# A change to a kernel

A Trainium2 kernel in raw Bass. Each change is traced through the code before it is run; then its result is given, and at the end why.

## The inputs

From the reference program:

~~~python
kernel_name = 'mk_macaron_d1_jaxref_r8_ae3ad2'
~~~

The reference program's inputs, by name, type and shape:

~~~text
L0_attn_x: float32 [4, 1024, 256]
L0_attn_Wq_sem: float32 [128, 256]
L0_attn_Wk_sem: float32 [128, 256]
L0_attn_Wq_geo: float32 [128, 256]
L0_attn_Wk_geo: float32 [128, 256]
L0_attn_Wv: float32 [256, 256]
L0_attn_Wo: float32 [256, 256]
L0_ffn_proj1: float32 [1024, 256]
L0_ffn_proj1_bias: float32 [1024]
L0_ffn_proj2: float32 [256, 1024]
L0_ffn_proj2_bias: float32 [256]
L0_ffn_gate_w: float32 [256, 8]
~~~

## The kernel

This version passes the check below. Parts that the changes do not touch are left out, as marked.

~~~python
from contextlib import ExitStack
import numpy as np
import concourse.bass as bass
from concourse import mybir
F32 = mybir.dt.float32
F32R = mybir.dt.float32r
BF16 = mybir.dt.bfloat16
ALU = mybir.AluOpType
ACT = mybir.ActivationFunctionType
AX = mybir.AxisListType
P = 128
B, S, D, HID, H = 4, 1024, 256, 1024, 16
DQ, DV = 16, 16
CH = 512
NCH = B * S // CH
CPB = S // CH
TT = CH // P
KT = D // P
MT = HID // P
GH = 4
HG = H // GH
NG = B * HG
QT = S // P
NPART = 3
Q_BLOCKS = (0, 0, 1, 1, 0, 2)
K_BLOCKS = (0, 1, 0, 1, 2, 0)
NB = len(Q_BLOCKS)
ROWS = NB * DQ
ROWS_M = ROWS + NPART
VW = 32
EPS = 1e-5
SCALE = 0.25
NEG = -3.0e38
RING = 3
PASSES = ((0, 0), (1, 0), (0, 1))
UNITS = [(c, j) for c in range(2) for j in range(4 * (c + 1))]
NU = len(UNITS)
def unit_span(c, j):
    q0 = max(CH * c, P * j)
    return q0, CH * (c + 1) - q0
DIAG = [u for u, (c, j) in enumerate(UNITS) if unit_span(c, j)[0] == P * j]
def score_items():
    items = []
    for i in range(QT):
        for part, k0 in enumerate(range(0, P * (i + 1), CH)):
            w = min(CH, P * (i + 1) - k0)
            per = min(GH, CH // w)
            items += [(i, part, tuple(range(h, h + per)), k0, w) for h in range(0, GH, per)]
    return items
ITEMS = score_items()
NI = len(ITEMS)
FIRST_HALF = sum(i < 4 for i, *_ in ITEMS)
STREAM = [("T1", 0)] + [("S", k) for k in range(FIRST_HALF + 4)] + [("T0", 0)] \
    + [("S", k) for k in range(FIRST_HALF + 4, NI)]
NS = len(STREAM)
def spread_stream():
    widths = [unit_span(*unit)[1] for unit in UNITS]
    columns = []
    for u, w in enumerate(widths):
        masks = 2 * P if u in DIAG else 0
        columns += [2 * w + masks, 2 * w + masks, 5 * widths[u - 1]]
    total, done, steps, x = sum(columns), 0, [], 0
    for c in columns:
        done += c
        end = max(x, round(NS * done / total))
        steps.append(range(x, end))
        x = end
    assert x == NS
    return steps
STEPS = spread_stream()
def wait(eng, sem, value):
    if not isinstance(value, int) or value > 0:
        eng.wait_ge(sem, value)
def hold(eng, sem, value, passed):
    if not isinstance(value, int) or value > 0:
        eng.wait_ge(sem, value)
        eng.sem_inc(passed, 1)
def macaron(nc, x, w1t, w2t, wqkt, wvt, wot, b1, b2, cos, sin, out):
    ctx = ExitStack()
    with ctx:
        sem = lambda name: ctx.enter_context(nc.semaphore(name))
        sb = lambda c, name, shape, dt=F32: c.enter_context(nc.sbuf_tensor(name, shape, dt))
        ps = lambda c, name, shape, dt=F32: c.enter_context(nc.psum_tensor(name, shape, dt))
        q_parts_d = nc.dram_tensor("q_parts_d", (B, NPART, H * DQ, S), BF16).ap()
        k_parts_d = nc.dram_tensor("k_parts_d", (B, NPART, H * DQ, S), BF16).ap()
        o_d = nc.dram_tensor("o_d", (NG * GH * VW, S), F32).ap()
# ... lines 87 to 93 left out
        ident = sb(ctx, "ident", [P, P])
# ... lines 95 to 109 left out
def mm3(nc, out, w, acts, w_last, k, nk):
    for n, (pw, pa) in enumerate(PASSES):
        last = nc.tensor.matmul(out, w(pw), acts(pa), start=(k == 0 and n == 0),
                                stop=(k == nk - 1 and n == len(PASSES) - 1))
    return last
def phase_a(nc, ctx, sb, ps, weights, small, x, x1, v_all, w1, w2, wqk, wv, b1_sb, hb2, ident, neg_half, cos_sb, sin_sb,
            q_parts_d, k_parts_d):
    sem = lambda name: ctx.enter_context(nc.semaphore(name))
# ... lines 118 to 123 left out
    NGB = 4
# ... lines 125 to 144 left out
    base_ready, hid_done, gelu_done, h_hi, h_lo = (sem(n) for n in ("base_ready", "hid_done", "gelu_done", "h_hi", "h_lo"))
# ... lines 146 to 149 left out
    dve_passed, pool_passed = sem("a_dve_passed"), sem("a_pool_passed")
# ... lines 151 to 155 left out
    @block.sync
    def _(sp):
        def load(t):
            wait(sp, xn_ready[0], TT * t)
            wait(sp, base_ready, TT * t)
            sp.dma_start(x_in[:], x_v[bass.ds(t, 1)].rearrange("o p a d -> (o p) a d")).then_inc(x_loaded, 16)
        def store(s):
            for i in range(4):
                dst = (q_parts_d, k_parts_d)[i // 2].rearrange("b n (c j) q -> b j c n q", j=4)
                sp.wait_ge(part2, 4 * s + i + 1)
                for jj in range(2):
                    d = dst[bass.ds(s // CPB, 1), 2 * (i % 2) + jj, :, :, bass.ds((s % CPB) * CH, CH)]
                    sp.dma_start(d.rearrange("o c n q -> (o c) n q"),
                                 parts[64 * jj:64 * jj + 64, i]).then_inc(stored[i], 16)
        for i in range(4):
            sp.sem_inc(stored[i], 32)
        load(0)
        for n, (src, _, _, _) in enumerate(weights):
            sp.dma_start(stage[n][:], src.rearrange("(k p) n -> p k n", p=P)).then_inc(w_loaded[n], 16)
            if n == 0:
                for dst, src in small:
                    sp.dma_start(dst, src).then_inc(small_loaded, 16)
        load(1)
        with sp.Fori(1, NCH - 1) as t:
            load(t + 1)
            store(t - 1)
        store(NCH - 2)
        store(NCH - 1)
        for i in range(4):
            sp.wait_ge(stored[i], 32 * (NCH + 1))
    @block.gpsimd
    def _(pool):
        def rstd_of(n, t):
            hold(pool, mean_ready[n], TT * (t + 1), pool_passed)
            nc.gpsimd.tensor_scalar(rstd[:, n], mv[:, n, :, 1], EPS, None, ALU.add).then_inc(ve_ready[n], 1)
            pool.wait_ge(ve_ready[n], t + 1)
            nc.gpsimd.tensor_tensor(rstd[:, n], rstd[:, n], neg_half[:], ALU.pow).then_inc(rstd_ready[n], 1)
        def residual_base(t):
            hold(pool, x_loaded, 16 * (t + 1), pool_passed)
            for a in range(TT):
                nc.gpsimd.tensor_tensor(x1[:, bass.ds(TT * t + a, 1), :].rearrange("p o d -> p (o d)"),
                                        x_in[:, a], hb2[:], ALU.add).then_inc(base_ready, 1)
        nc.gpsimd.memset(ident[:], 0.0).then_inc(consts, 1)
        nc.gpsimd.memset(neg_half[:], -0.5).then_inc(consts, 1)
        pool.wait_ge(consts, 2)
        nc.gpsimd.affine_select(out=ident[:], in_=ident[:], compare_op=ALU.not_equal, fill=1.0,
                                base=0, pattern=[[-1, P]], channel_multiplier=1).then_inc(consts, 1)
        rstd_of(0, 0)
        pool.wait_ge(hb2_ready, 1)
        residual_base(0)
        rstd_of(0, 1)
        residual_base(1)
        rstd_of(1, 0)
        with pool.Fori(1, NCH - 1) as t:
            rstd_of(0, t + 1)
            residual_base(t + 1)
            rstd_of(1, t)
        rstd_of(1, NCH - 1)
    @block.scalar
    def _(act):
        def hidden(t, m):
            act.wait_ge(hid_done, MT * t + m + 1)
            wait(act, h_lo, MT * t + m + 1 - NGB)
            nc.scalar.activation(g[:, m % NGB], hid_ps[:, m % 2], ACT.Gelu, bias=b1_sb[:, m:m + 1]).then_inc(gelu_done, 1)
        def upper(t, m):
            act.wait_ge(gelu_done, MT * t + m + 1)
            nc.scalar.activation(h[:, 0, m], g[:, m % NGB], ACT.Copy).then_inc(h_hi, 1)
        def gelus(t, ms):
            for m in ms:
                hidden(t, m)
                if m > ms[0]:
                    upper(t, m - 1)
            upper(t, ms[-1])
        def xt_upper(n, t):
            for k in range(KT):
                act.wait_ge(xt_ps_ready[n], KT * t + k + 1)
                nc.scalar.activation(xt[n][:, 0, k], tr_ps[:, k], ACT.Copy).then_inc(xt_hi[n], 1)
# ... lines 233 to 250 left out
        def body(t, first=False, last=False):
            gelus(t, range(0, MT // 2))
            if not first:
                xt_upper(1, t - 1)
            gelus(t, range(MT // 2, MT))
            if not last:
                xt_upper(0, t + 1)
            if not first:
                qkv_parts(t - 1)
        def weight_upper(n):
            act.wait_ge(w_loaded[n], 16)
            nc.scalar.activation(weights[n][1][:, 0], stage[n][:], ACT.Copy).then_inc(w_hi, 1)
        act.sem_inc(v_evac, 2)
        act.wait_ge(small_loaded, 16 * len(small))
        nc.scalar.activation(hb2[:], hb2[:], ACT.Copy, scale=0.5).then_inc(hb2_ready, 1)
        weight_upper(0)
        xt_upper(0, 0)
        for n in range(1, len(weights)):
            weight_upper(n)
        act.wait_ge(w_lo, 2)
        body(0, first=True)
        with act.Fori(1, NCH - 1) as t:
# ... lines 273 to 277 left out
    def _(dve):
        def src_of(n, t, a):
            return x_in[:, a] if n == 0 else x1[:, bass.ds(TT * t + a, 1), :].rearrange("p o d -> p (o d)")
# ... lines 281 to 291 left out
        def ln_apply(n, t):
            if n == 0:
                wait(dve, xt_ps_ready[1], KT * (t - 1))
            else:
                dve.wait_ge(xt_ps_ready[0], KT * (t + 2) if not isinstance(t, int) else KT * min(t + 2, NCH))
            dve.wait_ge(rstd_ready[n], t + 1)
            for a in range(TT):
                nc.vector.tensor_scalar(xn[:, a], src_of(n, t, a), mv[:, n, a, 0:1], rstd[:, n, a:a + 1],
                                        ALU.subtract, ALU.mult).then_inc(xn_ready[n], 1)
        def h_lower(t, ms):
            for m in ms:
                dve.wait_ge(h_hi, MT * t + m + 1)
                nc.vector.tensor_tensor(h[:, 1, m], g[:, m % NGB], h[:, 0, m].bitcast(F32),
                                        ALU.subtract).then_inc(h_lo, 1)
        def xt_lower(n, t):
            for k in range(KT):
                dve.wait_ge(xt_hi[n], KT * t + k + 1)
                nc.vector.tensor_tensor(xt[n][:, 1, k], tr_ps[:, k], xt[n][:, 0, k].bitcast(F32),
                                        ALU.subtract).then_inc(xt_lo[n], 1)
        def part_two(s, i):
            dve.wait_ge(part1, 4 * s + i + 1)
            nc.vector.tensor_tensor(parts[:, i, 2], res[:, i % 2], parts[:, i, 1],
                                    ALU.subtract).then_inc(part2, 1)
        def qkv_parts(s):
            for i in range(4):
# ... lines 317 to 329 left out
                if i >= 2:
                    dve.wait_ge(part2, 4 * s + i - 1)
                nc.vector.tensor_tensor(res[:, i % 2], src, parts[:, i, 0], ALU.subtract).then_inc(res_ready, 1)
                if i:
                    part_two(s, i - 1)
# ... lines 335 to 343 left out
        def body(t, first=False, last=False):
            h_lower(t, range(0, MT // 2))
            if not last:
                ln_stats(0, t + 1)
            if not first:
                xt_lower(1, t - 1)
            if not last:
                ln_apply(0, t + 1)
            h_lower(t, range(MT // 2, MT))
            if not last:
                xt_lower(0, t + 1)
            if not first:
                qkv_parts(t - 1)
            residual(t)
            ln_stats(1, t)
            ln_apply(1, t)
        def weight_lower(n):
            dve.wait_ge(w_hi, n + 1)
            nc.vector.tensor_tensor(weights[n][1][:, 1], stage[n][:], weights[n][1][:, 0].bitcast(F32),
                                    ALU.subtract).then_inc(w_lo, 1)
        ln_stats(0, 0)
        ln_apply(0, 0)
        weight_lower(0)
        xt_lower(0, 0)
        for n in range(1, len(weights)):
            weight_lower(n)
        dve.wait_ge(w_lo, len(weights))
        dve.wait_ge(small_loaded, 16 * len(small))
        body(0, first=True)
        with dve.Fori(1, NCH - 1) as t:
# ... lines 374 to 378 left out
    def _(pe):
        def transposes(n, t):
            pe.wait_ge(xn_ready[n], TT * (t + 1))
            if n == 0:
                wait(pe, xt_lo[1], KT * (t - 1))
            else:
                wait(pe, xt_lo[0], KT * (t + 2) if not isinstance(t, int) else KT * min(t + 2, NCH))
            for k in range(KT):
                for a in range(TT):
                    last = nc.tensor.transpose(tr_ps[:, k, P * a:P * (a + 1)], xn[:, a, P * k:P * (k + 1)], ident[:])
                last.then_inc(xt_ps_ready[n], 1)
        def ffn_up(t, ms):
            pe.wait_ge(xt_lo[0], KT * (t + 1))
            for m in ms:
                wait(pe, gelu_done, MT * t + m - 1)
                for k in range(KT):
                    last = mm3(nc, hid_ps[:, m % 2], lambda p: w1[:, p, k, P * m:P * (m + 1)],
                               lambda p: xt[0][:, p, k], None, k, KT)
                last.then_inc(hid_done, 1)
        def ffn_down(t, a):
            if a == 0:
                if isinstance(t, int) and t == 0:
                    pe.wait_ge(w_lo, len(weights))
                pe.wait_ge(h_lo, MT * (t + 1))
                wait(pe, x1_ready, TT * t)
            for k in range(MT):
                last = mm3(nc, y_ps[:, a // 2, (a % 2) * D:(a % 2 + 1) * D],
                           lambda p: h[:, p, k, P * a:P * (a + 1)], lambda p: w2[:, p, k], None, k, MT)
            last.then_inc(y_done, 1)
        def qk(s, m):
            if m == 0:
                pe.wait_ge(xt_lo[1], KT * (s + 1))
            if m < 2:
# ... lines 412 to 427 left out
        def body(t, first=False, last=False):
            ffn_up(t, range(0, MT // 2))
            if not first:
                transposes(1, t - 1)
            ffn_up(t, range(MT // 2, MT))
            if not last:
                transposes(0, t + 1)
            for a in range(TT):
                if not first:
                    if a == 0:
                        qk(t - 1, 0)
                        qk(t - 1, 1)
                    elif a < 3:
                        qk(t - 1, a + 1)
                    else:
                        values(t - 1, 0)
                ffn_down(t, a)
            if not first:
                values(t - 1, 1)
# ... lines 447 to 458 left out
def phase_b(nc, ctx, sb, ps, v_all, ident, q_parts_d, k_parts_d, o_d):
    sem = lambda name: ctx.enter_context(nc.semaphore(name))
    q_st = [sb(ctx, f"q_st{n}", [P, 2, GH, CH], BF16) for n in range(RING)]
    k_st = [sb(ctx, f"k_st{n}", [P, GH, S], BF16) for n in range(RING)]
    va = [sb(ctx, f"va{n}", [P, QT, GH, VW]) for n in range(RING)]
    probs = [sb(ctx, f"probs{n}", [P, GH, CH]) for n in range(RING)]
    ident_bf = sb(ctx, "ident_bf", [P, P], BF16)
    mask_bf = sb(ctx, "mask_bf", [P, P], BF16)
    mask_t_bf = sb(ctx, "mask_t_bf", [P, P], BF16)
    nmax = [sb(ctx, f"nmax{n}", [P, GH, 4]) for n in range(2)]
    pmax = sb(ctx, "pmax", [P, GH, 4, 2])
    n_row = [sb(ctx, f"n_row{n}", [GH * 4, P]) for n in range(2)]
    n_res = [sb(ctx, f"n_res{n}", [GH * 4, P]) for n in range(2)]
    n_part = [sb(ctx, f"n_part{n}", [GH * 4, NPART, P], BF16) for n in range(2)]
    o_sb = [sb(ctx, f"o_sb{n}", [P, CH]) for n in range(2)]
    st_ps = [ps(ctx, f"st_ps{n}", [P, 2, CH]) for n in range(2)]
    s_ps = ps(ctx, "s_ps", [P, 2, CH])
    pv_ps = ps(ctx, "pv_ps", [P, 2, CH])
    loaded = [sem(f"stack_loaded{n}") for n in range(RING)]
    consts, ones_rows, va_ready = sem("b_consts"), sem("ones_rows"), sem("va_ready")
    s_done, max_done, nmax1_ready = sem("s_done"), sem("max_done"), sem("nmax1_ready")
    nt_done, n_row_ready, split_step = sem("nt_done"), sem("n_row_ready"), sem("split_step")
    m_rows = [sem(f"m_rows{n}") for n in range(2)]
    st_done, exp_done, pv_done = (sem(n) for n in ("st_done", "exp_done", "pv_done"))
    o_ready, pool_passed = sem("o_ready"), sem("b_pool_passed")
    o_stored = [sem(f"o_stored{n}") for n in range(2)]
    NCONST = 6 + RING
    PER_LOAD = 16 * 3 * NB
# ... lines 487 to 491 left out
    def groups(eng, body):
        body(0, 0)
        with eng.Fori(0, (NG - 1) // RING - 1) as i:
            for r in range(1, RING + 1):
                body(RING * i + r, r % RING)
        for g in range(NG - RING, NG):
            body(g, g % RING)
    def is_last(g):
        return isinstance(g, int) and g == NG - 1
    @block.sync
    def _(sp):
        def load(g, r):
            for n in range(NB):
                rows = slice(DQ * n, DQ * (n + 1))
                src = ks_v[bass.ds(g // HG, 1), K_BLOCKS[n], bass.ds(g % HG, 1)]
                sp.dma_start(k_st[r][rows], src.rearrange("o e r h q -> (o e r) h q")).then_inc(loaded[r], 16)
                for half in range(2):
                    src = qs_v[bass.ds(g // HG, 1), Q_BLOCKS[n], bass.ds(g % HG, 1), :, :, CH * half:CH * (half + 1)]
                    sp.dma_start(q_st[r][rows, half], src.rearrange("o e r h q -> (o e r) h q")).then_inc(loaded[r], 16)
        def max_rows(half, g, r):
            sp.wait_ge(split_step, 4 * (2 * g + half) + 4)
            for part in range(NPART):
                sp.dma_start(q_st[r][ROWS + part:ROWS + part + 1, half].rearrange("p h q -> p (h q)"),
                             n_part[half][:, part, :]).then_inc(m_rows[half], 16)
        def store(c, g):
            sp.wait_ge(o_ready, 2 * g + c + 1)
            sp.dma_start(o_v[bass.ds(g, 1), :, CH * c:CH * (c + 1)].rearrange("o p q -> (o p) q"),
                         o_sb[c][:]).then_inc(o_stored[c], 16)
        def body(g, r):
            max_rows(1, g, r)
            if not isinstance(g, int) or g + 2 < NG:
                sp.wait_ge(st_done, 2 * NU * g + 1)
                load(g + 2, (r + 2) % RING)
            if not isinstance(g, int) or g + 1 < NG:
                max_rows(0, g + 1, (r + 1) % RING)
            store(0, g)
            store(1, g)
        load(0, 0)
        load(1, 1)
        max_rows(0, 0, 0)
        groups(sp, body)
        for c in range(2):
            sp.wait_ge(o_stored[c], 16 * NG)
    @block.gpsimd
    def _(pool):
        nc.gpsimd.memset(ident_bf[:], 0.0).then_inc(consts, 1)
        nc.gpsimd.memset(mask_bf[:], 0.0).then_inc(consts, 1)
        nc.gpsimd.memset(mask_t_bf[:], 0.0).then_inc(consts, 1)
        for r in range(RING):
            nc.gpsimd.memset(va[r][:, :, :, DV:VW], 1.0).then_inc(consts, 1)
        pool.wait_ge(consts, 3)
        nc.gpsimd.affine_select(out=mask_t_bf[:], in_=mask_t_bf[:], compare_op=ALU.is_ge, fill=NEG, base=0,
                                pattern=[[1, P]], channel_multiplier=-1).then_inc(consts, 1)
        nc.gpsimd.affine_select(out=ident_bf[:], in_=ident_bf[:], compare_op=ALU.not_equal, fill=1.0, base=0,
                                pattern=[[-1, P]], channel_multiplier=1).then_inc(consts, 1)
        nc.gpsimd.affine_select(out=mask_bf[:], in_=mask_bf[:], compare_op=ALU.is_ge, fill=NEG, base=0,
                                pattern=[[-1, P]], channel_multiplier=1).then_inc(consts, 1)
        def values(g, r):
            nc.gpsimd.tensor_copy(va[r][:, :, :, 0:DV],
                                  v_v[:, bass.ds(g, 1), :, :].rearrange("p o j (h d) -> p (o j) h d", h=GH)
                                  ).then_inc(va_ready, 1)
        def split(half, g):
            k = 2 * g + half
            hold(pool, n_row_ready, k + 1, pool_passed)
            nc.gpsimd.tensor_copy(n_part[half][:, 0], n_row[half][:]).then_inc(split_step, 1)
            pool.wait_ge(split_step, 4 * k + 1)
            nc.gpsimd.tensor_tensor(n_res[half][:], n_row[half][:], n_part[half][:, 0], ALU.subtract).then_inc(split_step, 1)
            hold(pool, split_step, 4 * k + 2, pool_passed)
            nc.gpsimd.tensor_copy(n_part[half][:, 1], n_res[half][:]).then_inc(split_step, 1)
            pool.wait_ge(split_step, 4 * k + 3)
            nc.gpsimd.tensor_tensor(n_part[half][:, 2], n_res[half][:], n_part[half][:, 1], ALU.subtract).then_inc(split_step, 1)
        def body(g, r):
            split(1, g)
            if not is_last(g):
                values(g + 1, (r + 1) % RING)
                split(0, g + 1)
        values(0, 0)
        split(0, 0)
        groups(pool, body)
    @block.vector
    def _(dve):
        for r in range(RING):
            nc.vector.memset(k_st[r][ROWS:ROWS_M], 1.0).then_inc(ones_rows, 1)
        def maxima(g, k):
            i, part, heads, _, w = ITEMS[k]
            dve.wait_ge(s_done, NI * g + k + 1)
            slot = (1 + STREAM[1:].index(("S", k))) % 2
            src = s_ps[:, slot, 0:w * len(heads)].rearrange("p (h k) -> p h k", k=w)
            h0, h1 = heads[0], heads[-1] + 1
            if i < 4:
                nc.vector.tensor_reduce(nmax[0][:, h0:h1, i], src, axis=AX.X, op=ALU.max, negate=True).then_inc(max_done, 1)
            else:
                nc.vector.tensor_reduce(pmax[:, h0:h1, i - 4, part], src, axis=AX.X, op=ALU.max).then_inc(max_done, 1)
        def all_maxima(g):
            for k in range(NI):
                maxima(g, k)
            dve.wait_ge(max_done, NI * (g + 1))
            nc.vector.tensor_reduce(nmax[1][:], pmax[:], axis=AX.X, op=ALU.max, negate=True).then_inc(nmax1_ready, 1)
        def body(g, r):
            if not is_last(g):
                all_maxima(g + 1)
        all_maxima(0)
        groups(dve, body)
    @block.scalar
    def _(act):
        def row(half, g):
            k = 2 * g + half
            x = STREAM.index((f"T{half}", 0))
            act.wait_ge(nt_done, k + 1)
            nc.scalar.activation(n_row[half][:], s_ps[0:GH * 4, x % 2, 0:P], ACT.Copy).then_inc(n_row_ready, 1)
        def exps(g, u):
            _, w = unit_span(*UNITS[u])
            for hp in range(2):
                act.wait_ge(st_done, 2 * (NU * g + u) + hp + 1)
                if hp == 0:
                    wait(act, pv_done, NU * g + u - RING + 1)
                nc.scalar.activation(probs[u % RING][:, 2 * hp:2 * hp + 2, 0:w], st_ps[hp][:, :, 0:w], ACT.Exp,
                                     scale=SCALE).then_inc(exp_done, 1)
                if (u, hp) == T_AT[1]:
                    row(1, g)
                if (u, hp) == T_AT[0] and not is_last(g):
                    row(0, g + 1)
        def evacuate(c, g):
            last_unit = 3 if c == 0 else NU - 1
            act.wait_ge(pv_done, NU * g + last_unit + 1)
            wait(act, o_stored[c], 16 * g)
            nc.scalar.activation(o_sb[c][:], pv_ps[:, c], ACT.Copy).then_inc(o_ready, 1)
        def body(g, r):
            for u in range(NU):
                exps(g, u)
                if u == 5:
                    evacuate(0, g)
                if u == 1 and not (isinstance(g, int) and g == 0):
                    evacuate(1, g - 1)
            if is_last(g):
                evacuate(1, g)
        row(0, 0)
        groups(act, body)
    @block.tensor
    def _(pe):
        def slot_free(g, x):
            y = x - 2
            g, y = (g, y) if y >= 0 else (g - 1, y + NS)
            kind, k = STREAM[y]
            if isinstance(g, int) and (g < 0 or (g == 0 and y == 0)):
                return
            if kind == "S":
                pe.wait_ge(max_done, NI * g + k + 1)
            elif kind == "T0":
                pe.wait_ge(n_row_ready, 2 * g + 1)
            else:
                pe.wait_ge(n_row_ready, 2 * (g - 1) + 2)
        def stream(g, x, r):
            kind, k = STREAM[x]
            slot_free(g, x)
            if kind == "S":
                _, _, heads, k0, w = ITEMS[k]
                i = ITEMS[k][0]
                for n, hd in enumerate(heads):
                    o = s_ps[:, x % 2, n * w:(n + 1) * w]
                    diagonal = k0 + w == P * (i + 1)
                    last = nc.tensor.matmul(o, q_st[r][0:ROWS, i // 4, hd, P * (i % 4):P * (i % 4 + 1)],
                                            k_st[r][0:ROWS, hd, k0:k0 + w], start=True, stop=not diagonal)
                    if diagonal:
                        last = nc.tensor.matmul(o[:, w - P:w], ident_bf[:], mask_bf[:], start=False, stop=True)
                last.then_inc(s_done, 1)
                return
            if kind == "T0":
                pe.wait_ge(max_done, NI * g + FIRST_HALF)
            else:
                pe.wait_ge(nmax1_ready, g)
            nc.tensor.matmul(s_ps[0:GH * 4, x % 2, 0:P], nmax[int(kind[1])][:].rearrange("p h t -> p (h t)"),
                             ident[:], start=True, stop=True).then_inc(nt_done, 1)
        def scores(g, u, hp, r):
            c, j = UNITS[u]
            q0, w = unit_span(c, j)
            if j == 0 and hp == 0:
                pe.wait_ge(m_rows[c], 16 * NPART * (g + 1))
            wait(pe, exp_done, 2 * (NU * g + u) + hp - 1)
            for n in range(2):
                hd = 2 * hp + n
                last = nc.tensor.matmul(st_ps[hp][:, n, 0:w], k_st[r][0:ROWS_M, hd, P * j:P * (j + 1)],
                                        q_st[r][0:ROWS_M, c, hd, q0 - CH * c:q0 - CH * c + w],
                                        start=True, stop=u not in DIAG)
                if u in DIAG:
                    last = nc.tensor.matmul(st_ps[hp][:, n, 0:P], ident_bf[:], mask_t_bf[:], start=False, stop=True)
            last.then_inc(st_done, 1)
        def sums(g, u, r):
            c, j = UNITS[u]
            q0, w = unit_span(c, j)
            pe.wait_ge(exp_done, 2 * (NU * g + u) + 2)
            if j == 0:
                wait(pe, o_ready, 2 * g + c - 1)
                if c == 0:
                    pe.wait_ge(va_ready, g + 1)
            for hd in range(GH):
                last = nc.tensor.matmul(pv_ps[VW * hd:VW * (hd + 1), c, q0 - CH * c:q0 - CH * c + w],
                                        va[r][:, j, hd, :], probs[u % RING][:, hd, 0:w],
                                        start=j == 0, stop=j == 4 * (c + 1) - 1)
            last.then_inc(pv_done, 1)
        def body(g, r):
            nxt = (r + 1) % RING
            def stream_step(u, n):
                for x in STEPS[3 * u + n]:
                    if x == 1 and not is_last(g):
                        pe.wait_ge(loaded[nxt], PER_LOAD * ((g + 1) // RING + 1))
                    if not is_last(g) or x == 0:
                        stream(g + 1, x, nxt)
            for u in range(NU):
                scores(g, u, 0, r)
                stream_step(u, 0)
                scores(g, u, 1, r)
                stream_step(u, 1)
                if u:
                    sums(g, u - 1, r)
                elif not (isinstance(g, int) and g == 0):
                    sums(g - 1, NU - 1, (r - 1) % RING)
                stream_step(u, 2)
            if is_last(g):
                sums(g, NU - 1, r)
        pe.wait_ge(consts, NCONST)
        pe.wait_ge(ones_rows, RING)
        pe.wait_ge(loaded[0], PER_LOAD)
        for x in range(1, NS):
            stream(0, x, 0)
        groups(pe, body)
T_AT = {n: next((k // 3, min(k % 3, 1)) for k in range(3 * NU) if STREAM.index((f"T{n}", 0)) in STEPS[k])
        for n in range(2)}
def phase_c(nc, ctx, sb, ps, x1, w1, w2, wo, b1_sb, hb2, ident, neg_half, o_d, out):
    sem = lambda name: ctx.enter_context(nc.semaphore(name))
    num = sb(ctx, "num", [P, KT, CH])
# ... lines 723 to 732 left out
    NGB = 4
# ... lines 734 to 745 left out
    hid_done, gelu_done, h_hi, h_lo = (sem(n) for n in ("c_hid_done", "c_gelu_done", "c_h_hi", "c_h_lo"))
    y_done, y_ready, y_stored = sem("c_y_done"), sem("c_y_ready"), sem("c_y_stored")
    dve_passed, pool_passed = sem("c_dve_passed"), sem("c_pool_passed")
# ... lines 749 to 751 left out
    @block.sync
    def _(sp):
        def load(t):
            wait(sp, att_ready, t)
            for k in range(KT):
                for s, dst in ((0, num), (1, den)):
                    src = o_v[bass.ds(t // CPB, 1), k, s, :, :, bass.ds((t % CPB) * CH, CH)]
                    sp.dma_start(dst[:, k, :], src.rearrange("o e r q -> (o e) r q")).then_inc(o_loaded, 16)
        def store(t):
            sp.wait_ge(y_ready, TT * (t + 1))
            sp.dma_start(out_v[bass.ds(t, 1)].rearrange("o p a d -> (o p) a d"), y[:]).then_inc(y_stored, 16)
        load(0)
        load(1)
        load(2)
        store(0)
        with sp.Fori(1, NCH - 2) as t:
            load(t + 2)
            store(t)
        store(NCH - 2)
        store(NCH - 1)
        sp.wait_ge(y_stored, 16 * NCH)
    @block.gpsimd
    def _(pool):
        def norm(t):
            hold(pool, mean_ready, TT * (t + 1), pool_passed)
            nc.gpsimd.tensor_scalar(ve[:], mv[:, :, 1], EPS, None, ALU.add).then_inc(ve_ready, 1)
            pool.wait_ge(ve_ready, t + 1)
            nc.gpsimd.tensor_tensor(rstd[:], ve[:], neg_half[:], ALU.pow).then_inc(rstd_ready, 1)
        def residual_base(t):
            hold(pool, xn_ready, TT * (t + 1), pool_passed)
            for a in range(TT):
                place = x1[:, bass.ds(TT * t + a, 1), :].rearrange("p o d -> p (o d)")
                nc.gpsimd.tensor_tensor(place, place, hb2[:], ALU.add).then_inc(base_ready, 1)
        norm(0)
        residual_base(0)
        norm(1)
        residual_base(1)
        with pool.Fori(1, NCH - 1) as t:
            norm(t + 1)
            residual_base(t + 1)
    @block.scalar
    def _(act):
        def hidden(t, m):
            act.wait_ge(hid_done, MT * t + m + 1)
            wait(act, h_lo, MT * t + m + 1 - NGB)
            nc.scalar.activation(g[:, m % NGB], hid_ps[:, m % 2], ACT.Gelu, bias=b1_sb[:, m:m + 1]).then_inc(gelu_done, 1)
        def upper(t, m):
            act.wait_ge(gelu_done, MT * t + m + 1)
            nc.scalar.activation(h[:, 0, m], g[:, m % NGB], ACT.Copy).then_inc(h_hi, 1)
        def gelus(t, ms):
            for m in ms:
                hidden(t, m)
                if m > ms[0]:
                    upper(t, m - 1)
            upper(t, ms[-1])
        def xt_upper(t):
            for k in range(KT):
                act.wait_ge(xt_ps_ready, KT * t + k + 1)
                nc.scalar.activation(xt[:, 0, k], tr_ps[:, k], ACT.Copy).then_inc(xt_hi, 1)
        def att_upper(t):
            act.wait_ge(att_ready, t + 1)
            wait(act, wo_done, TT * t)
            nc.scalar.activation(att_p[:, 0], att[:], ACT.Copy).then_inc(att_hi, 1)
        def body(t, nxt=True, second=True):
            gelus(t, range(MT // 2))
            gelus(t, range(MT // 2, MT))
            if nxt:
                xt_upper(t + 1)
            if second:
                att_upper(t + 2)
        att_upper(0)
        xt_upper(0)
        att_upper(1)
        body(0)
        with act.Fori(1, NCH - 2) as t:
            body(t)
        body(NCH - 2, second=False)
        body(NCH - 1, nxt=False, second=False)
    @block.vector
    def _(dve):
        def x1_tile(t, a):
            return x1[:, bass.ds(TT * t + a, 1), :].rearrange("p o d -> p (o d)")
        def attention_rows(t):
            dve.wait_ge(o_loaded, 64 * (t + 1))
            wait(dve, att_lo, t)
            for k in range(KT):
                nc.vector.reciprocal(rden[:, k], den[:, k]).then_inc(rden_ready, 1)
            dve.wait_ge(rden_ready, KT * (t + 1))
            nc.vector.tensor_tensor(att[:], num[:], rden[:], ALU.mult).then_inc(att_ready, 1)
        def att_lower(t):
            dve.wait_ge(att_hi, t + 1)
            nc.vector.tensor_tensor(att_p[:, 1], att[:], att_p[:, 0].bitcast(F32), ALU.subtract).then_inc(att_lo, 1)
        def residual_attention(t):
            for a in range(TT):
                dve.wait_ge(wo_done, TT * t + 2 * (a // 2) + 2)
                nc.vector.tensor_tensor(x1_tile(t, a), wo_ps[:, a // 2, (a % 2) * D:(a % 2 + 1) * D],
                                        x1_tile(t, a), ALU.add).then_inc(x2_ready, 1)
        def layernorm(t):
            hold(dve, xn_ready, TT * t, dve_passed)
            for a in range(TT):
                hold(dve, x2_ready, TT * t + a + 1, dve_passed)
                nc.vector.bn_stats(stats[:, a], x1_tile(t, a)).then_inc(stats_done, 1)
            for a in range(TT):
                hold(dve, stats_done, TT * t + a + 1, dve_passed)
                nc.vector.bn_aggr(mv[:, a], stats[:, a]).then_inc(mean_ready, 1)
            dve.wait_ge(rstd_ready, t + 1)
            wait(dve, xt_ps_ready, KT * t)
            for a in range(TT):
                nc.vector.tensor_scalar(xn[:, a], x1_tile(t, a), mv[:, a, 0:1], rstd[:, a:a + 1],
                                        ALU.subtract, ALU.mult).then_inc(xn_ready, 1)
        def h_lower(t, ms):
            for m in ms:
                dve.wait_ge(h_hi, MT * t + m + 1)
                nc.vector.tensor_tensor(h[:, 1, m], g[:, m % NGB], h[:, 0, m].bitcast(F32),
                                        ALU.subtract).then_inc(h_lo, 1)
        def xt_lower(t):
            for k in range(KT):
                dve.wait_ge(xt_hi, KT * t + k + 1)
                nc.vector.tensor_tensor(xt[:, 1, k], tr_ps[:, k], xt[:, 0, k].bitcast(F32),
                                        ALU.subtract).then_inc(xt_lo, 1)
        def residual(t):
            dve.wait_ge(base_ready, TT * (t + 1))
            wait(dve, y_stored, 16 * t)
            for a in range(TT):
                dve.wait_ge(y_done, TT * t + 2 * (a // 2) + 2)
                nc.vector.scalar_tensor_tensor(y[:, a], y_ps[:, a // 2, (a % 2) * D:(a % 2 + 1) * D], 0.5,
                                               x1_tile(t, a), ALU.mult, ALU.add).then_inc(y_ready, 1)
        def body(t, nxt=True, second=True):
            h_lower(t, range(MT // 2))
            if nxt:
                residual_attention(t + 1)
                layernorm(t + 1)
            h_lower(t, range(MT // 2, MT))
            if nxt:
                xt_lower(t + 1)
            if second:
                attention_rows(t + 2)
                att_lower(t + 2)
            residual(t)
        attention_rows(0)
        att_lower(0)
        residual_attention(0)
        layernorm(0)
        xt_lower(0)
        attention_rows(1)
        att_lower(1)
        body(0)
        with dve.Fori(1, NCH - 2) as t:
            body(t)
# ... lines 901 to 903 left out
    def _(pe):
        def project(t):
            pe.wait_ge(att_lo, t + 1)
            wait(pe, x2_ready, TT * t)
            for a in range(TT):
                for k in range(KT):
                    last = mm3(nc, wo_ps[:, a // 2, (a % 2) * D:(a % 2 + 1) * D],
                               lambda p: att_p[:, p, k, P * a:P * (a + 1)], lambda p: wo[:, p, k], None, k, KT)
                last.then_inc(wo_done, 1)
        def transposes(t):
            pe.wait_ge(xn_ready, TT * (t + 1))
            for k in range(KT):
                for a in range(TT):
                    last = nc.tensor.transpose(tr_ps[:, k, P * a:P * (a + 1)], xn[:, a, P * k:P * (k + 1)], ident[:])
                last.then_inc(xt_ps_ready, 1)
        def ffn_up(t, ms):
            pe.wait_ge(xt_lo, KT * (t + 1))
            for m in ms:
                wait(pe, gelu_done, MT * t + m - 1)
                for k in range(KT):
                    last = mm3(nc, hid_ps[:, m % 2], lambda p: w1[:, p, k, P * m:P * (m + 1)],
                               lambda p: xt[:, p, k], None, k, KT)
                last.then_inc(hid_done, 1)
        def ffn_down(t):
            pe.wait_ge(h_lo, MT * (t + 1))
            wait(pe, y_ready, TT * t)
            for a in range(TT):
                for k in range(MT):
                    last = mm3(nc, y_ps[:, a // 2, (a % 2) * D:(a % 2 + 1) * D],
                               lambda p: h[:, p, k, P * a:P * (a + 1)], lambda p: w2[:, p, k], None, k, MT)
                last.then_inc(y_done, 1)
        def body(t, nxt=True):
            ffn_up(t, range(MT // 2))
            if nxt:
                project(t + 1)
            ffn_up(t, range(MT // 2, MT))
            if nxt:
                transposes(t + 1)
            ffn_down(t)
        project(0)
        transposes(0)
        body(0)
        with pe.Fori(1, NCH - 1) as t:
            body(t)
        body(NCH - 1, nxt=False)
def rope_tables():
    inv_freq = (np.float32(1.0) / np.float32(10000.0) ** (np.arange(0, 8, 2, dtype=np.float32) / np.float32(8)))
    ang = np.arange(S, dtype=np.float32)[None, :] * inv_freq.astype(np.float32)[:, None]
    rows = np.arange(P) % 4
    sign = np.where(np.arange(P) < P // 2, 1.0, -1.0).astype(np.float32)
    return np.cos(ang)[rows], np.sin(ang)[rows] * sign[:, None]
def kernel(**inputs):
# ... lines 956 to 958 left out
    def rows(w):
        return w.reshape(H, 2, 4, D).transpose(1, 0, 2, 3).reshape(P, D)
# ... lines 961 to 970 left out
    args = [nc.dram_tensor(k, v.shape, mybir.dt.from_np(v.dtype), kind="ExternalInput").ap() for k, v in arrays.items()]
    args.append(nc.dram_tensor("out_0", (B * S, D), F32, kind="ExternalOutput").ap())
# ... lines 973 to 976 left out
~~~

## The check

Each version is built for the chip and then run in the instruction-level simulator with its race detector on. The run must end, and the outputs must be finite and agree with the reference within bounds. A version can fail by a data race, a semaphore race, a deadlock, NaN or inf, wrong values, a read of memory that it has not written, or a refusal by the build. The simulator fills memory that was never written with NaN and refuses most reads of bytes that still belong to an earlier tile.

## Change 1, to the kernel above

~~~diff
--- before.py
+++ after.py
@@ -50,9 +50,12 @@
 ITEMS = score_items()
 NI = len(ITEMS)
 FIRST_HALF = sum(i < 4 for i, *_ in ITEMS)
-STREAM = [("T1", 0)] + [("S", k) for k in range(FIRST_HALF + 4)] + [("T0", 0)] \
-    + [("S", k) for k in range(FIRST_HALF + 4, NI)]
+STREAM = [("S", k) for k in range(NI)]
+STREAM.insert(FIRST_HALF + 4, ("T0", 0))
+STREAM.insert(3, ("T1", 0))
 NS = len(STREAM)
+BANKS = 3
+assert NS % BANKS == RING % BANKS + 1
 def spread_stream():
     widths = [unit_span(*unit)[1] for unit in UNITS]
     columns = []
@@ -399,9 +402,10 @@
             if a == 0:
                 if isinstance(t, int) and t == 0:
                     pe.wait_ge(w_lo, len(weights))
-                pe.wait_ge(h_lo, MT * (t + 1))
                 wait(pe, x1_ready, TT * t)
             for k in range(MT):
+                if a == 0:
+                    pe.wait_ge(h_lo, MT * t + k + 1)
                 last = mm3(nc, y_ps[:, a // 2, (a % 2) * D:(a % 2 + 1) * D],
                            lambda p: h[:, p, k, P * a:P * (a + 1)], lambda p: w2[:, p, k], None, k, MT)
             last.then_inc(y_done, 1)
@@ -467,13 +471,13 @@
     mask_t_bf = sb(ctx, "mask_t_bf", [P, P], BF16)
     nmax = [sb(ctx, f"nmax{n}", [P, GH, 4]) for n in range(2)]
     pmax = sb(ctx, "pmax", [P, GH, 4, 2])
-    n_row = [sb(ctx, f"n_row{n}", [GH * 4, P]) for n in range(2)]
-    n_res = [sb(ctx, f"n_res{n}", [GH * 4, P]) for n in range(2)]
-    n_part = [sb(ctx, f"n_part{n}", [GH * 4, NPART, P], BF16) for n in range(2)]
+    n_res = [sb(ctx, f"n_res{n}", [P, GH, 4]) for n in range(2)]
+    n_part = [sb(ctx, f"n_part{n}", [P, NPART, GH, 4], BF16) for n in range(2)]
+    n_row = [sb(ctx, f"n_row{n}", [NPART * GH * 4, P], BF16) for n in range(2)]
     o_sb = [sb(ctx, f"o_sb{n}", [P, CH]) for n in range(2)]
     st_ps = [ps(ctx, f"st_ps{n}", [P, 2, CH]) for n in range(2)]
-    s_ps = ps(ctx, "s_ps", [P, 2, CH])
-    pv_ps = ps(ctx, "pv_ps", [P, 2, CH])
+    s_ps = ps(ctx, "s_ps", [P, BANKS, CH])
+    pv_ps = ps(ctx, "pv_ps", [P, CH])
     loaded = [sem(f"stack_loaded{n}") for n in range(RING)]
     consts, ones_rows, va_ready = sem("b_consts"), sem("ones_rows"), sem("va_ready")
     s_done, max_done, nmax1_ready = sem("s_done"), sem("max_done"), sem("nmax1_ready")
@@ -509,10 +513,9 @@
                     src = qs_v[bass.ds(g // HG, 1), Q_BLOCKS[n], bass.ds(g % HG, 1), :, :, CH * half:CH * (half + 1)]
                     sp.dma_start(q_st[r][rows, half], src.rearrange("o e r h q -> (o e r) h q")).then_inc(loaded[r], 16)
         def max_rows(half, g, r):
-            sp.wait_ge(split_step, 4 * (2 * g + half) + 4)
-            for part in range(NPART):
-                sp.dma_start(q_st[r][ROWS + part:ROWS + part + 1, half].rearrange("p h q -> p (h q)"),
-                             n_part[half][:, part, :]).then_inc(m_rows[half], 16)
+            sp.wait_ge(n_row_ready, 2 * g + half + 1)
+            sp.dma_start(q_st[r][ROWS:ROWS_M, half].rearrange("p h (t q) -> p (h t) q", q=P),
+                         n_row[half][:]).then_inc(m_rows[half], 16)
         def store(c, g):
             sp.wait_ge(o_ready, 2 * g + c + 1)
             sp.dma_start(o_v[bass.ds(g, 1), :, CH * c:CH * (c + 1)].rearrange("o p q -> (o p) q"),
@@ -552,10 +555,14 @@
                                   ).then_inc(va_ready, 1)
         def split(half, g):
             k = 2 * g + half
-            hold(pool, n_row_ready, k + 1, pool_passed)
-            nc.gpsimd.tensor_copy(n_part[half][:, 0], n_row[half][:]).then_inc(split_step, 1)
+            wait(pool, nt_done, k - 1)
+            if half == 0:
+                hold(pool, max_done, NI * g + FIRST_HALF, pool_passed)
+            else:
+                hold(pool, nmax1_ready, g + 1, pool_passed)
+            nc.gpsimd.tensor_copy(n_part[half][:, 0], nmax[half][:]).then_inc(split_step, 1)
             pool.wait_ge(split_step, 4 * k + 1)
-            nc.gpsimd.tensor_tensor(n_res[half][:], n_row[half][:], n_part[half][:, 0], ALU.subtract).then_inc(split_step, 1)
+            nc.gpsimd.tensor_tensor(n_res[half][:], nmax[half][:], n_part[half][:, 0], ALU.subtract).then_inc(split_step, 1)
             hold(pool, split_step, 4 * k + 2, pool_passed)
             nc.gpsimd.tensor_copy(n_part[half][:, 1], n_res[half][:]).then_inc(split_step, 1)
             pool.wait_ge(split_step, 4 * k + 3)
@@ -572,34 +579,34 @@
     def _(dve):
         for r in range(RING):
             nc.vector.memset(k_st[r][ROWS:ROWS_M], 1.0).then_inc(ones_rows, 1)
-        def maxima(g, k):
+        def maxima(g, k, r):
             i, part, heads, _, w = ITEMS[k]
             dve.wait_ge(s_done, NI * g + k + 1)
-            slot = (1 + STREAM[1:].index(("S", k))) % 2
-            src = s_ps[:, slot, 0:w * len(heads)].rearrange("p (h k) -> p h k", k=w)
+            bank = (r + STREAM.index(("S", k))) % BANKS
+            src = s_ps[:, bank, 0:w * len(heads)].rearrange("p (h k) -> p h k", k=w)
             h0, h1 = heads[0], heads[-1] + 1
             if i < 4:
                 nc.vector.tensor_reduce(nmax[0][:, h0:h1, i], src, axis=AX.X, op=ALU.max, negate=True).then_inc(max_done, 1)
             else:
                 nc.vector.tensor_reduce(pmax[:, h0:h1, i - 4, part], src, axis=AX.X, op=ALU.max).then_inc(max_done, 1)
-        def all_maxima(g):
+        def all_maxima(g, r):
             for k in range(NI):
-                maxima(g, k)
+                maxima(g, k, r)
             dve.wait_ge(max_done, NI * (g + 1))
             nc.vector.tensor_reduce(nmax[1][:], pmax[:], axis=AX.X, op=ALU.max, negate=True).then_inc(nmax1_ready, 1)
         def body(g, r):
             if not is_last(g):
-                all_maxima(g + 1)
-        all_maxima(0)
+                all_maxima(g + 1, (r + 1) % RING)
+        all_maxima(0, 0)
         groups(dve, body)
     @block.scalar
     def _(act):
-        def row(half, g):
-            k = 2 * g + half
-            x = STREAM.index((f"T{half}", 0))
-            act.wait_ge(nt_done, k + 1)
-            nc.scalar.activation(n_row[half][:], s_ps[0:GH * 4, x % 2, 0:P], ACT.Copy).then_inc(n_row_ready, 1)
-        def exps(g, u):
+        def row(half, g, r):
+            bank = (r + STREAM.index((f"T{half}", 0))) % BANKS
+            act.wait_ge(nt_done, 2 * g + half + 1)
+            wait(act, m_rows[half], 16 * g)
+            nc.scalar.activation(n_row[half][:], s_ps[0:NPART * GH * 4, bank, 0:P], ACT.Copy).then_inc(n_row_ready, 1)
+        def exps(g, u, r):
             _, w = unit_span(*UNITS[u])
             for hp in range(2):
                 act.wait_ge(st_done, 2 * (NU * g + u) + hp + 1)
@@ -608,32 +615,32 @@
                 nc.scalar.activation(probs[u % RING][:, 2 * hp:2 * hp + 2, 0:w], st_ps[hp][:, :, 0:w], ACT.Exp,
                                      scale=SCALE).then_inc(exp_done, 1)
                 if (u, hp) == T_AT[1]:
-                    row(1, g)
+                    row(1, g, (r + 1) % RING)
                 if (u, hp) == T_AT[0] and not is_last(g):
-                    row(0, g + 1)
+                    row(0, g + 1, (r + 1) % RING)
         def evacuate(c, g):
             last_unit = 3 if c == 0 else NU - 1
             act.wait_ge(pv_done, NU * g + last_unit + 1)
             wait(act, o_stored[c], 16 * g)
-            nc.scalar.activation(o_sb[c][:], pv_ps[:, c], ACT.Copy).then_inc(o_ready, 1)
+            nc.scalar.activation(o_sb[c][:], pv_ps[:], ACT.Copy).then_inc(o_ready, 1)
         def body(g, r):
             for u in range(NU):
-                exps(g, u)
-                if u == 5:
+                exps(g, u, r)
+                if u == 4:
                     evacuate(0, g)
-                if u == 1 and not (isinstance(g, int) and g == 0):
+                if u == 0 and not (isinstance(g, int) and g == 0):
                     evacuate(1, g - 1)
             if is_last(g):
                 evacuate(1, g)
-        row(0, 0)
+        row(0, 0, 0)
         groups(act, body)
     @block.tensor
     def _(pe):
         def slot_free(g, x):
-            y = x - 2
+            y = x - BANKS
             g, y = (g, y) if y >= 0 else (g - 1, y + NS)
             kind, k = STREAM[y]
-            if isinstance(g, int) and (g < 0 or (g == 0 and y == 0)):
+            if isinstance(g, int) and (g < 0 or (g == 0 and kind == "T1")):
                 return
             if kind == "S":
                 pe.wait_ge(max_done, NI * g + k + 1)
@@ -643,12 +650,13 @@
                 pe.wait_ge(n_row_ready, 2 * (g - 1) + 2)
         def stream(g, x, r):
             kind, k = STREAM[x]
+            bank = (r + x) % BANKS
             slot_free(g, x)
             if kind == "S":
                 _, _, heads, k0, w = ITEMS[k]
                 i = ITEMS[k][0]
                 for n, hd in enumerate(heads):
-                    o = s_ps[:, x % 2, n * w:(n + 1) * w]
+                    o = s_ps[:, bank, n * w:(n + 1) * w]
                     diagonal = k0 + w == P * (i + 1)
                     last = nc.tensor.matmul(o, q_st[r][0:ROWS, i // 4, hd, P * (i % 4):P * (i % 4 + 1)],
                                             k_st[r][0:ROWS, hd, k0:k0 + w], start=True, stop=not diagonal)
@@ -656,17 +664,15 @@
                         last = nc.tensor.matmul(o[:, w - P:w], ident_bf[:], mask_bf[:], start=False, stop=True)
                 last.then_inc(s_done, 1)
                 return
-            if kind == "T0":
-                pe.wait_ge(max_done, NI * g + FIRST_HALF)
-            else:
-                pe.wait_ge(nmax1_ready, g)
-            nc.tensor.matmul(s_ps[0:GH * 4, x % 2, 0:P], nmax[int(kind[1])][:].rearrange("p h t -> p (h t)"),
-                             ident[:], start=True, stop=True).then_inc(nt_done, 1)
+            half = int(kind[1])
+            pe.wait_ge(split_step, 8 * g + 4 if kind == "T0" else 8 * g)
+            nc.tensor.matmul(s_ps[0:NPART * GH * 4, bank, 0:P], n_part[half][:].rearrange("p n h t -> p (n h t)"),
+                             ident_bf[:], start=True, stop=True).then_inc(nt_done, 1)
         def scores(g, u, hp, r):
             c, j = UNITS[u]
             q0, w = unit_span(c, j)
             if j == 0 and hp == 0:
-                pe.wait_ge(m_rows[c], 16 * NPART * (g + 1))
+                pe.wait_ge(m_rows[c], 16 * (g + 1))
             wait(pe, exp_done, 2 * (NU * g + u) + hp - 1)
             for n in range(2):
                 hd = 2 * hp + n
@@ -681,11 +687,11 @@
             q0, w = unit_span(c, j)
             pe.wait_ge(exp_done, 2 * (NU * g + u) + 2)
             if j == 0:
-                wait(pe, o_ready, 2 * g + c - 1)
+                wait(pe, o_ready, 2 * g + c)
                 if c == 0:
                     pe.wait_ge(va_ready, g + 1)
             for hd in range(GH):
-                last = nc.tensor.matmul(pv_ps[VW * hd:VW * (hd + 1), c, q0 - CH * c:q0 - CH * c + w],
+                last = nc.tensor.matmul(pv_ps[VW * hd:VW * (hd + 1), q0 - CH * c:q0 - CH * c + w],
                                         va[r][:, j, hd, :], probs[u % RING][:, hd, 0:w],
                                         start=j == 0, stop=j == 4 * (c + 1) - 1)
             last.then_inc(pv_done, 1)
@@ -693,9 +699,9 @@
             nxt = (r + 1) % RING
             def stream_step(u, n):
                 for x in STEPS[3 * u + n]:
-                    if x == 1 and not is_last(g):
+                    if x == 0 and not is_last(g):
                         pe.wait_ge(loaded[nxt], PER_LOAD * ((g + 1) // RING + 1))
-                    if not is_last(g) or x == 0:
+                    if not is_last(g) or STREAM[x][0] == "T1":
                         stream(g + 1, x, nxt)
             for u in range(NU):
                 scores(g, u, 0, r)
@@ -712,8 +718,9 @@
         pe.wait_ge(consts, NCONST)
         pe.wait_ge(ones_rows, RING)
         pe.wait_ge(loaded[0], PER_LOAD)
-        for x in range(1, NS):
-            stream(0, x, 0)
+        for x in range(NS):
+            if STREAM[x][0] != "T1":
+                stream(0, x, 0)
         groups(pe, body)
 T_AT = {n: next((k // 3, min(k % 3, 1)) for k in range(3 * NU) if STREAM.index((f"T{n}", 0)) in STEPS[k])
         for n in range(2)}
@@ -846,7 +853,7 @@
                 dve.wait_ge(wo_done, TT * t + 2 * (a // 2) + 2)
                 nc.vector.tensor_tensor(x1_tile(t, a), wo_ps[:, a // 2, (a % 2) * D:(a % 2 + 1) * D],
                                         x1_tile(t, a), ALU.add).then_inc(x2_ready, 1)
-        def layernorm(t):
+        def statistics(t):
             hold(dve, xn_ready, TT * t, dve_passed)
             for a in range(TT):
                 hold(dve, x2_ready, TT * t + a + 1, dve_passed)
@@ -854,6 +861,7 @@
             for a in range(TT):
                 hold(dve, stats_done, TT * t + a + 1, dve_passed)
                 nc.vector.bn_aggr(mv[:, a], stats[:, a]).then_inc(mean_ready, 1)
+        def normalize(t):
             dve.wait_ge(rstd_ready, t + 1)
             wait(dve, xt_ps_ready, KT * t)
             for a in range(TT):
@@ -877,10 +885,13 @@
                 nc.vector.scalar_tensor_tensor(y[:, a], y_ps[:, a // 2, (a % 2) * D:(a % 2 + 1) * D], 0.5,
                                                x1_tile(t, a), ALU.mult, ALU.add).then_inc(y_ready, 1)
         def body(t, nxt=True, second=True):
-            h_lower(t, range(MT // 2))
+            h_lower(t, range(1))
             if nxt:
                 residual_attention(t + 1)
-                layernorm(t + 1)
+                statistics(t + 1)
+            h_lower(t, range(1, MT // 2))
+            if nxt:
+                normalize(t + 1)
             h_lower(t, range(MT // 2, MT))
             if nxt:
                 xt_lower(t + 1)
@@ -891,7 +902,8 @@
         attention_rows(0)
         att_lower(0)
         residual_attention(0)
-        layernorm(0)
+        statistics(0)
+        normalize(0)
         xt_lower(0)
         attention_rows(1)
         att_lower(1)
@@ -925,18 +937,19 @@
                                lambda p: xt[:, p, k], None, k, KT)
                 last.then_inc(hid_done, 1)
         def ffn_down(t):
-            pe.wait_ge(h_lo, MT * (t + 1))
             wait(pe, y_ready, TT * t)
             for a in range(TT):
                 for k in range(MT):
+                    if a == 0:
+                        pe.wait_ge(h_lo, MT * t + k + 1)
                     last = mm3(nc, y_ps[:, a // 2, (a % 2) * D:(a % 2 + 1) * D],
                                lambda p: h[:, p, k, P * a:P * (a + 1)], lambda p: w2[:, p, k], None, k, MT)
                 last.then_inc(y_done, 1)
         def body(t, nxt=True):
-            ffn_up(t, range(MT // 2))
+            ffn_up(t, range(2))
             if nxt:
                 project(t + 1)
-            ffn_up(t, range(MT // 2, MT))
+            ffn_up(t, range(2, MT))
             if nxt:
                 transposes(t + 1)
             ffn_down(t)
~~~

### Trace

1. Hunks in the diff's order.
- STREAM: T1 moves from index 0 to index 3, T0 goes to index 16; BANKS = 3 with an assert.
- Phase A `ffn_down`: one `h_lo` wait per k for a == 0.
- Phase B buffers: `n_res`, `n_part`, `n_row` reshaped, `s_ps` three banks, `pv_ps` one bank.
- `max_rows`: one DMA from `n_row`, waiting on `n_row_ready`.
- `split`: reads `nmax` directly, waits on `nt_done`, `max_done`, `nmax1_ready`.
- Vector and scalar: `bank = (r + x) % BANKS`; `row` waits on `m_rows`; evacuations move to u == 4 and u == 0.
- Tensor: `slot_free` looks back BANKS, T items transpose `n_part` after `split_step`; `sums` waits `o_ready` at 2g + c; the last group streams only T1; the prologue skips T1.
- Phase C: `layernorm` split in two, `ffn_down` waits per k, `project` moves earlier.

2. Counts. For i = 0..3 the items number 1, 2, 4, 4, so FIRST_HALF = 11. For i = 4..7 they number 5, 6, 8, 8, so NI = 38 and NS = 40. The assert is 40 % 3 == 3 % 3 + 1, or 1 == 1. STREAM holds S0..S2 at 0..2, T1 at 3, S3..S14 at 4..15, T0 at 16, S15..S37 at 17..39. NG = 16, NU = 12.

3. Do the banks agree between writer and reader? Position 40g + x is congruent to g + x mod 3, and r = g % 3, so `bank = (r + x) % BANKS` rotates without a jump. T0 of group 0 is written in bank 16 % 3 = 1, and `row(0, 0, 0)` reads bank 1. T1 of group g is written in stream g + 1 with `nxt`, and `row(1, g, (r + 1) % RING)` uses the same r. These agree. PSUM banks are 4 for `st_ps`, 3 for `s_ps` and 1 for `pv_ps`: the eight the Trainium skill gives.

4. Phase A `ffn_down`. At a = 0, k the wait is `h_lo` at MT*t + k + 1, and `h_lower` increments in m order, so `h[:, :, k]` is complete. After k = 7 the total is MT*(t + 1), which covers a = 1..3. Closed.

5. Layout of the new row parts. `n_part` as stationary is [128, 48] in order (n h t), the output is [48, 128], and the DMA's target `"p h (t q) -> p (h t) q"` walks p, h, t, q in the same order, 6144 elements on each side. The values are already bf16, so the BF16 copy out of PSUM into SBUF loses nothing. `ident_bf` is covered by `pe.wait_ge(consts, NCONST)`.

6. Can DVE overwrite `nmax` while Pool splits it? `nmax[0]` for g + 1 is written after S0 of stream g + 1, which PE issues after T0 of g, and T0 waited `split_step` at 8g + 4. `nmax[1]` for g + 1 follows S37 of stream g + 1, behind T1 with its wait at 8(g + 1), equal to 4(2g + 1) + 4. `n_part` reuse is held by `wait(pool, nt_done, k - 1)`, since T number k - 2 raises `nt_done` to k - 1. `n_row` reuse is held by `wait(act, m_rows[half], 16 * g)`. All ordered.

7. Prologue of PE, stream 0. x = 0, 1, 2 look at group -1 and return. x = 4 looks at y = 1 and waits `max_done` at 2. x = 6 looks at y = 3, the skipped T1, and returns; is bank 0, last used by S0, then free? PE has already passed `max_done` at 2, and DVE reduces S0 before S1, so S0 was read. x = 16 looks at y = 13, S12, and waits for 13, then `split_step` at 4. x = 19 waits `n_row_ready` at 1 from `row(0, 0, 0)`. The prologue completes.

8. Middle trip, g = 5, stream(6, x). x = 0 gives y = 37 in group 5, S35, `max_done` at 38*5 + 36. x = 3 gives y = 0 in group 6, S0, `max_done` at 38*6 + 1; S0 of group 6 was just issued at x = 0, and DVE is in `all_maxima(6)`. This wait is met. x = 6 waits `n_row_ready` at 12, and `row(1, 5)` is the twelfth. STEPS put x = 3 at (u, n) = (1, 0), and x = 6 in the third part of u = 1, so ACT reaches `row` after `exps(1, hp 0)`, whose scores precede it. No cycle here.

9. `pv_ps` with one bank. `sums(g, 4)` waits `o_ready` at 2g + 1, from `evacuate(0, g)` after `exps(g, 4)`; that waits `pv_done` at 12g + 4, from `sums(g, 3)`, which PE issues in trip u = 4. `sums(g, 0)` waits 2g, from `evacuate(1, g - 1)` at u = 0, which needs `sums(g - 1, 11)`, issued in trip u = 0. Closed.

10. Last trip, g = 15. The gate is `if not is_last(g) or STREAM[x][0] == "T1": stream(g + 1, x, nxt)`, so only x = 3 is issued, as stream(16, 3, nxt). It calls `slot_free(16, 3)`: y = 3 - 3 = 0, and `y >= 0` keeps g = 16. `kind, k = STREAM[0]` is ("S", 0). The early return needs g < 0, or g == 0 with T1, and does not apply. What remains is `pe.wait_ge(max_done, NI * g + k + 1)` = 38*16 + 1 = 609.

11. Who could raise `max_done` to 609? Only `maxima` increments it, 38 times for each of groups 0..15, or 608 in all. DVE's body is guarded by `if not is_last(g)`, and S0 of group 16 is never issued since its kind is not T1. In the former order T1 stood at x = 0 with y = -2, so the lookback landed in group 15. Now the lookback lands on an item that never ran.

12. Consequence. PE stops inside trip u = 1 of group 15. `nt_done` never reaches 32, so ACT stops in `row(1, 15, ...)`; `n_row_ready` never reaches 32, so SP stops in `max_rows(1, 15, ...)`. No other engine raises `max_done`. The stop holds on every schedule.

13. Phase C runs after this point. Its split of `layernorm` keeps `mean_ready` before `rstd_ready`, and `h_lower(t, range(1))` needs m = 0, which `ffn_up(t, range(2))` supplies before `project(t + 1)`. No earlier fault appears there. The omitted lines (`kernel`, `ln_stats`, `values` and others) do not increment phase B's `max_done`, whose use is printed.

14. Weighing: the races and bank reuse examined close, while the wait for 609 against a final 608 is certain. The forecast is a hang of the tensor queue in the last group of phase B.

Verdict before the run: it deadlocks (chance of passing: 2 in 100).

### Result

The version deadlocked.

~~~text
DeadlockException: Deadlock detected!
simulate(): machine quiescent with 5 timeline(s) still parked — deadlock:
  The program has branches, so an instruction said to be still to come may never run.
  Core 0: PE is stuck at I-6688 (EventSemaphore, just before kernel.py:669): max_done (Sem154) is 608 and must be >= 609. Everything found on this core that adds to it has run; DVE I-3325 (TensorReduce, kernel.py:591) is the last in program order.
  Core 0: SP is stuck at I-2225 (DMACopy, kernel.py:517): n_row_ready (Sem157) is 31 and must be >= 32. ACT I-4124 (Activation, kernel.py:608) would add 1, but comes 1 instruction after I-4123, where ACT is stuck.
  Core 0: DVE is stuck at I-6853 (EventSemaphore, just before kernel.py:845): barrier_Pool_Activation_PE_DVE_SP_release (Sem97) is 0 and must be >= 1. PL I-6858 (EventSemaphore, just before kernel.py:784) would add 4, but comes 1 instruction after I-6857, where PL is stuck; 1 more instruction would add to it.
  Core 0: PL is stuck at I-6857 (EventSemaphore, just after kernel.py:569): barrier_Pool_Activation_PE_DVE_SP_gather (Sem96) is 1 and must be >= 4. SP I-6854 (Drain, just before kernel.py:766) would add 1, but comes 5 instructions after I-2225, where SP is stuck; 6 more instructions would add to it.
  Core 0: ACT is stuck at I-4123 (EventSemaphore, just before kernel.py:608): nt_done (Sem156) is 31 and must be >= 32. PE I-6689 (Matmult, kernel.py:669) would add 1, but comes 1 instruction after I-6688, where PE is stuck.
~~~

## Trying a fix

Steps 10 to 12 found this: PE's `max_done`, 608 against 609, is S0 of the unissued group 16; SP and ACT follow. `slot_free(16, 3)` can name bank 1's last issued user instead: one more rotation back, position 37 of group 15, S35, count 606.

~~~diff
--- before.py
+++ after.py
@@ -639,4 +639,6 @@
         def slot_free(g, x):
             y = x - BANKS
+            if isinstance(g, int) and g == NG:
+                y -= BANKS
             g, y = (g, y) if y >= 0 else (g - 1, y + NS)
             kind, k = STREAM[y]
~~~

Only `stream(16, 3, 1)` reaches the new branch: y becomes -3, then 37 in group 15, and 606 lies within the final 608. T1 then raises `nt_done` to 32, `row(1, 15, 1)` reads the same bank 1, and `n_row_ready` reaches 32. The remaining risk is phase C, which had not run: its split `layernorm`, earlier `project` and per-k `h_lo` waits. Their orders close in the printed lines, so a pass is likely. Chance of passing: 88 in 100.

The patched version passed the check.

The pass confirms that the patched wait can be met and that phase C, which had not run before, meets the check; the patched version was not run on a chip. The patch cures the fault and gives up no part of the change. Its count of 606 adds no order, since T1's `split_step` at 128 already implies 608. Capping the awaited `max_done` at `NI * NG` would also do. No hunk was tested alone.

## Why change 1 failed

A wait can be met only if the awaited count is at most what the issued instructions add in all. The rule is the code's arithmetic. Before the change T1 stood at x = 0 and `y = x - 2` was negative, so the last lookback fell in group 15, which is issued whole. On a chip the wait could not be met either: the Trainium skill on hangs lists unsatisfiable semaphore waits as a cause. Not run.

The trace in hindsight. The forecast was right. Steps 10 and 11 decided it, and step 12's two followers appear in the message, each one short. Step 13 speaks of left-out lines, saying they "do not increment phase B's `max_done`"; the message bears this out, since its 608 is just what the printed `maxima` adds in all, and everything found that adds to it has run.

To carry over. When a reordered stream or a longer lookback changes which earlier item frees a slot, recompute that item for each shortened trip, and check that the awaited count does not exceed the final total and that this wait, or another before the write, covers the slot's last issued user.
